# A change to a kernel

A Trainium2 kernel in raw Bass. Each change is traced through the code before it is run; then its result is given, and at the end why.

## The inputs

From the reference program:

~~~python
kernel_name = 'mk_decoder_postln_d2_seqx_r4_8d17c4'
~~~

The reference program's inputs, by name, type and shape:

~~~text
x: float32 [8, 256, 256]
ctx_768: float32 [8, 256, 192]
mask_BxS_bf1: bool [8, 256]
mask_BxS2_bf1: bool [8, 256]
L0_attn_in_proj_w: float32 [1024, 256]
L0_attn_conv_w: float32 [512, 1, 4]
L0_attn_conv_b: float32 [512]
L0_attn_x_proj_w: float32 [33, 512]
L0_attn_dt_proj_w: float32 [512, 1]
L0_attn_dt_proj_b: float32 [512]
L0_attn_A_log: float32 [512, 16]
L0_attn_D: float32 [512]
L0_attn_out_proj_w: float32 [256, 512]
L0_xattn_Wq: float32 [256, 512]
L0_xattn_Wk: float32 [192, 512]
L0_xattn_Wv: float32 [192, 512]
L0_xattn_Wo: float32 [512, 256]
L0_xattn_bo: float32 [256]
L0_ffn_gate_w: float32 [16, 256]
L0_ffn_w1: float32 [16, 256, 1024]
L0_ffn_w2: float32 [16, 1024, 256]
L1_attn_ln1_scale: float32 [256]
L1_attn_ln1_bias: float32 [256]
L1_attn_wq: float32 [256, 16, 16]
L1_attn_wk: float32 [256, 16, 16]
L1_attn_wv: float32 [256, 16, 16]
L1_attn_wo: float32 [16, 16, 256]
L1_attn_ln2_scale: float32 [256]
L1_attn_ln2_bias: float32 [256]
L1_attn_w1: float32 [256, 1024]
L1_attn_b1: float32 [1024]
L1_attn_w2: float32 [1024, 256]
L1_attn_b2: float32 [256]
L1_xattn_Wq: float32 [256, 128]
L1_xattn_Wk: float32 [192, 128]
L1_xattn_Wv: float32 [192, 256]
L1_xattn_W_film_in: float32 [256, 512]
L1_xattn_b_film_in: float32 [512]
L1_xattn_W_film_out: float32 [256, 512]
L1_xattn_b_film_out: float32 [512]
L1_xattn_g_norm_in: float32 [256]
L1_xattn_b_norm_in: float32 [256]
L1_xattn_g_norm_out: float32 [256]
L1_xattn_b_norm_out: float32 [256]
L1_xattn_g_ffn: float32 [256]
L1_xattn_b_ffn: float32 [256]
L1_xattn_W1: float32 [256, 1024]
L1_xattn_b1: float32 [1024]
L1_xattn_W2: float32 [1024, 256]
L1_xattn_b2: float32 [256]
L1_xattn_log_dt: float32 [256]
L1_xattn_A_re: float32 [256, 64]
L1_xattn_A_im: float32 [256, 64]
L1_xattn_C_re: float32 [256, 64]
L1_xattn_C_im: float32 [256, 64]
L1_xattn_D_skip: float32 [256]
L1_xattn_mod_gate: float32 []
L1_ffn_w_q: float32 [256, 2048]
L1_ffn_bn_gamma: float32 [2048]
L1_ffn_bn_beta: float32 [2048]
L1_ffn_keys: float32 [8, 64, 2, 128]
L1_ffn_down_embed: float32 [4096, 256]
L1_ffn_up_embed: float32 [4096, 256]
~~~

## The kernel

This version passes the check below. Parts that the changes do not touch are left out, as marked.

~~~python
from contextlib import ExitStack, contextmanager
import numpy as np
import concourse.bass as bass
from concourse import mybir
P = 128
B, S, D = 8, 256, 256
T = B * S
NT = T // P
KD = D // P
G4 = 512
F32 = mybir.dt.float32
BF16 = mybir.dt.bfloat16
# ... lines 13 to 21 left out
        self.eng, self.sem, self.n, self.base = eng, sem, 0, 0
    def link(self, ins):
        self.n += 1
        ins.then_inc(self.sem, 1)
        self.eng.wait_ge(self.sem, self.base + self.n)
# ... lines 27 to 40 left out
class Stage:
# ... lines 42 to 49 left out
    def sb(self, name, shape, dt=F32):
        return self.ctx.enter_context(self.nc.sbuf_tensor(f"{self.name}_{name}", shape, dt))
    def ps(self, name, shape, dt=F32):
        return self.ctx.enter_context(self.nc.psum_tensor(f"{self.name}_{name}", shape, dt))
    def sem(self, name):
        self.semaphores.append(self.nc.alloc_semaphore(f"{self.name}_{name}"))
        return self.semaphores[-1]
    def block(self):
        return self.nc.Block(f"{self.name}_block")
class Loads:
# ... lines 60 to 67 left out
    def wait(self, eng):
        eng.wait_ge(self.loaded, 16 * len(self.pairs))
class Inputs:
    def __init__(self, nc, name):
        self.nc, self.name, self.buffers, self.pairs = nc, name, ExitStack(), []
    def sb(self, name, shape, dt=F32):
        return self.buffers.enter_context(self.nc.sbuf_tensor(f"{self.name}_{name}", shape, dt, side="right"))
    def ready(self):
        self.loads = Loads(self.nc, f"{self.name}_inputs", self.pairs)
# ... lines 77 to 84 left out
def stage_load(nc, io, X, XT, ident, with_x):
    loads = [(XT[:], io["xT"].rearrange("(k p) t -> p k t", p=P)), (ident[:], io["ident"])]
    loads = Loads(nc, "first", loads + ([load_tokens(io, X)] if with_x else []))
# ... lines 88 to 104 left out
def products(nc, name, jobs, loads, dve_only=False, ahead=(), beside=None, evictor_needs=(), follow=None, joined=()):
# ... lines 106 to 178 left out
def finish_norm(nc, name, X, XT, ident, residual, total=None, base=None, out=None, also=None, eps=EPS5,
# ... lines 180 to 183 left out
    RB, LAG = 4, 3
    with Stage(nc, name) as st:
        R = st.ps("R", [P, RB, 512])
        TP = st.ps("TP", [P, 2, 512])
# ... lines 188 to 272 left out
        self.x, self.out, self.ident = x, out, ident
# ... lines 274 to 283 left out
        ch = Chain(v, self.chain)
# ... lines 285 to 302 left out
def norm_only(nc, name, x, out, XT, ident, base=None, eps=EPS5, scale=None, bias=None, loads=None, ahead=(),
              store=None):
    with Stage(nc, name) as st:
        TP = st.ps("TP", [P, 4, 512])
# ... lines 307 to 319 left out
        with st.block() as block:
# ... lines 321 to 376 left out
            def _(act):
                if loads:
                    loads.wait(act)
                for g in range(NT // GT + 1):
# ... lines 381 to 384 left out
                    if g and XT is not None:
                        for t in range((g - 1) * GT, g * GT):
                            act.wait_ge(turned, t + 1)
                            tok = slice(t * P, (t + 1) * P)
                            if scale is None:
                                act.activation(XT[:, :, tok], TP[:, t % 4, 0:D].rearrange("p (k n) -> p k n", k=KD),
                                               ACT.Copy).then_inc(turned_read, 1)
# ... lines 392 to 396 left out
DI, DS, DC = 512, 16, 4
NBC = 2 * DS + 1
NCH = DI // P
# ... lines 400 to 405 left out
def stage_mamba(nc, io, X, XT, ident, KF, inputs):
    with ExitStack() as outer:
        U = outer.enter_context(nc.sbuf_tensor("mamba_U", [P, NPASS, HALF], F32))
        WO = outer.enter_context(nc.sbuf_tensor("mamba_WO", [P, NCH, D], F32))
        with Stage(nc, "mamba") as st:
# ... lines 411 to 413 left out
            CW = st.sb("CW", [P, NCH, DC])
# ... lines 415 to 419 left out
            with Stage(nc, "mamba_in") as s2:
# ... lines 421 to 446 left out
                with s2.block() as block:
                    @block.sync
                    def _(sp):
# ... lines 450 to 453 left out
                        sp.dma_start(CW[:], io["L0_attn_conv_w"].rearrange("(k p) o n -> p k (o n)", p=P)).then_inc(loaded, 16)
# ... lines 455 to 462 left out
                        x_load.wait(sp)
# ... lines 464 to 525 left out
                    def _(v):
# ... lines 527 to 540 left out
                        for g in range(NG):
                            for c in range(NCH):
# ... lines 543 to 550 left out
                                v.sem_inc(u_read, 1)
# ... lines 552 to 560 left out
            with Stage(nc, "scan") as s3:
# ... lines 562 to 572 left out
                YL = s3.sb("YL", [P, 2, DI])
# ... lines 574 to 576 left out
                TP = s3.ps("TP", [P, SLOTS, DI])
# ... lines 578 to 613 left out
                with s3.block() as block:
                    @block.sync
                    def _(sp):
                        sp.wait_ge(rows_written, 16 * NG)
                        for r in range(NROW):
# ... lines 619 to 621 left out
                            sp.dma_start(BS[:, r % ROWS, :], brows[s:s + 1, g * G4:(g + 1) * G4].to_broadcast([P, G4])).then_inc(b_loaded[r % ROWS], 16)
# ... lines 623 to 680 left out
                    def _(act):
# ... lines 682 to 696 left out
                        def keep(g, tb):
# ... lines 698 to 700 left out
                            act.activation(YS[:, tb, :], YT[:, tb, :], ACT.Copy).then_inc(y_copied, 1)
                        act.wait_ge(c_turned, 1)
                        act.activation(CT[:], TP[:, 0, :].rearrange("p (t s) -> p t s", s=2 * DS)[:, :, DS:], ACT.Copy).then_inc(c_copied, 1)
# ... lines 704 to 790 left out
def stage_xattn(nc, io, X, XT, ident, KF, inputs):
    with Stage(nc, "xa") as st:
# ... lines 793 to 795 left out
        with Stage(nc, "xb") as s1:
            KT = s1.sb("KT", [P, NIN, T])
            V = s1.sb("V", [P, NT, INNER])
            CT, WQ, WK, WV = inputs.CT, inputs.WQ, inputs.WK, inputs.WV
# ... lines 800 to 824 left out
def attention(nc, ident, QT, KT, V, X, BO, out_loads):
    NU = B * NIN
    SCALE = float(DH) ** -0.5
    with Stage(nc, "attn") as st:
# ... lines 829 to 833 left out
        SC = st.ps("SC", [P, 2, 4, S])
        TP = st.ps("TP", [P, 2, 2, S])
# ... lines 836 to 847 left out
        with st.block() as block:
# ... lines 849 to 889 left out
            def _(act):
# ... lines 891 to 898 left out
                def out_copy(m):
                    act.wait_ge(out_ready, m + 1)
                    b, c = m // NIN, m % NIN
                    act.activation(QT[:, c, b * S:(b + 1) * S], OT[:, m % 2, 0:S], ACT.Copy).then_inc(out_copied, 1)
                exps(0)
                for m in range(NU):
# ... lines 905 to 909 left out
                    act.activation(PT[:, m % 2, 0], TP[:, 0], ACT.Copy).then_inc(turned_act, 1)
# ... lines 911 to 914 left out
            def _(pool):
                HALVES = NU // NT
                out_loads.wait(pool)
                for m in range(NU):
# ... lines 919 to 923 left out
                    part = slice(m % HALVES * (D // HALVES), (m % HALVES + 1) * (D // HALVES))
# ... lines 925 to 951 left out
HC_ = CAP // 2
# ... lines 953 to 955 left out
NF = 2 * 2
# ... lines 957 to 961 left out
class ContextProducts:
    RING = 4
    def __init__(self, nc, st, io, tables):
        self.io = io
# ... lines 966 to 972 left out
        self.loads = Loads(nc, "context", load_context(io, self.CT) + load_split(self.WK, io["L1_xattn_Wk"]) + load_split(self.WV, io["L1_xattn_Wv"]))
# ... lines 974 to 977 left out
    def tensor(self, pe):
        self.loads.wait(pe)
# ... lines 980 to 1002 left out
class S4dTables:
    def __init__(self, keep, st, io):
        self.io = io
# ... lines 1006 to 1058 left out
    def exponents(self, v):
        ch = self.small = Chain(v, self.small_chain)
# ... lines 1061 to 1072 left out
        v.tensor_tensor(W[:, 1:4, :], W[:, 1:4, :], W[:, 4:7, :], ALU.subtract).then_inc(self.exponents_ready, 1)
# ... lines 1074 to 1079 left out
        ch = self.small
# ... lines 1081 to 1102 left out
    def gpsimd_program(self, pool):
        ch = Chain(pool, self.pool_chain)
        def wide(x):
            return x.rearrange("p (d o) -> p d o", o=1).to_broadcast([P, D, LO])
        for n, x in enumerate((self.UU, self.U2, self.VV)):
# ... lines 1108 to 1110 left out
            pool.tensor_tensor(x[:], x[:], self.TT[:], ALU.subtract).then_inc(self.fraction_ready, 1)
# ... lines 1112 to 1141 left out
def moe_route(nc, io, X, XT, ident, TO, FROM, WT, dispatch, first_loads, tables):
    with Stage(nc, "route") as st:
# ... lines 1144 to 1179 left out
        with st.block() as block:
# ... lines 1181 to 1216 left out
            def _(v):
# ... lines 1218 to 1241 left out
                v.sem_inc(onehot_ready, 1)
# ... lines 1243 to 1272 left out
def moe_experts(nc, io, ident, dispatch, answers, kernel, tables, context, W1, W2, first_loads):
# ... lines 1274 to 1279 left out
    with Stage(nc, "experts") as st:
# ... lines 1281 to 1286 left out
        TP = st.ps("TP", [P, 512])
        HP = st.ps("HP", [P, 4, 512])
        YT = st.ps("YT", [P, 512])
        YP = st.ps("YP", [HC_, 2, D])
# ... lines 1291 to 1302 left out
        y_ready = st.sem("y_ready")
# ... lines 1304 to 1306 left out
        with st.block() as block:
            @block.sync
            def _(sp):
# ... lines 1310 to 1312 left out
                for e in range(NE):
                    if e >= 2:
                        sp.wait_ge(y_ready, e - 1)
# ... lines 1316 to 1337 left out
            def _(pe):
# ... lines 1339 to 1366 left out
                for e in range(NE):
                    if e >= 2:
                        pe.wait_ge(w_loaded[e % 2], 32 * (e // 2))
                    else:
                        first_loads.wait(pe)
# ... lines 1372 to 1396 left out
                    ins.then_inc(y_ready, 1)
# ... lines 1398 to 1401 left out
            def _(act):
                for e in range(NE):
                    for q in (0, 2):
                        act.wait_ge(hid_ready, 4 * e + q + 1)
                        if e >= 2:
                            act.wait_ge(y_ready, e - 1)
                        out, hid = relu_out(e, q)
                        act.activation(out, hid, ACT.Relu).then_inc(relu_act, 1)
                    act.wait_ge(y_ready, e + 1)
                    if e >= 2:
                        act.wait_ge(y_turned, e - 1)
                    act.activation(YS[:, e % 2].rearrange("p k n -> p (k n)"), YT[:, 0:KD * CAP], ACT.Copy).then_inc(ys_copied, 1)
                    tables.scalar_step(act, e + 1)
            @block.vector
            def _(v):
# ... lines 1417 to 1421 left out
                def answers_out(e):
# ... lines 1423 to 1425 left out
                    v.tensor_copy(YE[:, e % 2], YP[:]).then_inc(y_copied, 1)
# ... lines 1427 to 1430 left out
                for e in range(NE):
                    for q in (1, 3):
                        v.wait_ge(hid_ready, 4 * e + q + 1)
                        if e >= 2:
                            v.wait_ge(y_ready, e - 1)
# ... lines 1436 to 1450 left out
LHC = LH // LC
# ... lines 1452 to 1456 left out
def mlp(nc, name, XT, W1, B1, HT, func, loads, base, B2, ahead):
    with Stage(nc, name) as st:
# ... lines 1459 to 1462 left out
        with st.block() as block:
            @block.tensor
            def _(pe):
                loads.wait(pe)
# ... lines 1467 to 1477 left out
            def _(pool):
                loads.wait(pool)
                add_row(pool, base, B2)
            @block.scalar
            def _(act):
                loads.wait(act)
# ... lines 1484 to 1494 left out
        self.X = X
# ... lines 1496 to 1505 left out
def combine_norms(nc, name, late, X1, XT, ident, GA, ones, rest, scale, bias, loads, ahead):
    GROUPS = (slice(0, 2), slice(2, 6), slice(6, 10), slice(10, 14), slice(14, 16))
    NG = len(GROUPS)
    X, MV, RS, NB = late.X, late.MV, late.RS, late.NB
    with Stage(nc, name) as st:
        TP = st.ps("TP", [P, 4, 512])
# ... lines 1512 to 1524 left out
        with st.block() as block:
# ... lines 1526 to 1539 left out
            def _(v):
                ch = Chain(v, dve_chain)
                for g in range(NG + 1):
# ... lines 1543 to 1555 left out
                    if g:
# ... lines 1557 to 1560 left out
                        for t in tiles(g - 1):
                            v.tensor_scalar(X1[:, t, :], X[:, t, :], MV[:, t, 0:1], RS[:, 1, t:t + 1], ALU.subtract, ALU.mult).then_inc(normed, 1)
# ... lines 1563 to 1573 left out
            def _(act):
                loads.wait(act)
# ... lines 1576 to 1586 left out
def stage_performer(nc, io, X, XT, ident, KF, inputs):
    with Stage(nc, "pf") as st:
        LN = st.sb("LN", [P, 4, KD])
# ... lines 1590 to 1595 left out
        mlp_loads = Loads(nc, "pfmlp", [(W1[:], io["L1_attn_w1"].rearrange("(k p) n -> p k n", p=P)), (B1[:], io["L1_attn_b1"]),
                                        (W2[:], io["L1_attn_w2"].rearrange("(k p) n -> p k n", p=P)), (B2[:], io["L1_attn_b2"])])
        with Stage(nc, "pg") as s1:
# ... lines 1599 to 1602 left out
            WQ = s1.sb("WQ", [P, KD, LQ * P])
# ... lines 1604 to 1609 left out
            loads = Loads(nc, "pfproj", [(WQ[:], io["L1_attn_wq"].rearrange("(k p) n -> p k n", p=P)),
# ... lines 1611 to 1617 left out
            combine_norms(nc, "pfln1", late, X1, XT, ident, GA, VA[:].rearrange("p t h d -> p (t h) d")[:, :, LD:2 * LD], inputs, scale=LN[:, 0, :], bias=LN[:, 1, :],
                          loads=Loads(nc, "pfln1", [(LN[:], io["L1_attn_ln"])]), ahead=[loads])
# ... lines 1620 to 1657 left out
def turn_tiles(nc, name, Y, YT, ident):
    with Stage(nc, name) as st:
        TP = st.ps("TP", [P, 4, 512])
        turned = st.sem("turned")
        read = st.sem("read")
        with st.block() as block:
# ... lines 1664 to 1672 left out
            def _(act):
                for t in range(NT):
                    act.wait_ge(turned, t + 1)
                    act.activation(YT[:, :, t * P:(t + 1) * P], TP[:, t % 4, 0:D].rearrange("p (k n) -> p k n", k=KD), ACT.Copy).then_inc(read, 1)
def performer_core(nc, ident, QT, KT, VA, MASK, AO):
    NU = B * LC
    HALF = LHC // 2
    with Stage(nc, "pfcore") as st:
# ... lines 1681 to 1683 left out
        SC = st.ps("SC", [P, LHC, 512])
        OP = st.ps("OP", [P, 2, 512])
        TP = st.ps("TP", [P, 2, 512])
# ... lines 1687 to 1695 left out
        with st.block() as block:
# ... lines 1697 to 1738 left out
            def _(act):
                def rest(m):
# ... lines 1741 to 1743 left out
                    act.activation(A[:, m % 2, HALF:LHC].rearrange("p h a q -> p h (a q)"), SC[:, HALF:LHC, 0:3 * P], ACT.Copy).then_inc(rest_copied, 1)
                def out_copy(m):
# ... lines 1746 to 1748 left out
                    act.activation(OS[:, m % 2, :], OP[:, m % 2, 0:S], ACT.Copy).then_inc(out_copied, 1)
# ... lines 1750 to 1762 left out
            def _(v):
                ch = Chain(v, dve_chain)
                def norm(m):
                    b, c = m // LC, m % LC
                    v.wait_ge(turned, m + 1)
                    tp = TP[:, m % 2, 0:S].rearrange("p (a h d) -> p a h d", a=2, h=LHC)
# ... lines 1769 to 1773 left out
                    v.tensor_tensor(heads[:, :, :, c % PAR, :],
                                    tp[:, :, :, 0:LD], RD[:].rearrange("p a (h o) -> p a h o", o=1).to_broadcast([P, 2, LHC, LD]),
                                    ALU.mult).then_inc(normed, 1)
                for m in range(NU):
# ... lines 1778 to 1780 left out
                    v.tensor_tensor(A[:, m % 2, 0:HALF].rearrange("p h a q -> p h (a q)"), SC[:, 0:HALF, 0:3 * P],
                                    MASK[:].rearrange("p (o a) q -> p o (a q)", o=1).to_broadcast([P, HALF, 3 * P]), ALU.mult).then_inc(masked, 1)
                    if m >= 3:
                        norm(m - 3)
                for m in range(NU - 3, NU):
                    norm(m)
# ... lines 1787 to 1798 stand in the diff
        B2 = st.sb("B2", [P, D])
        LN = st.sb("LN", [P, 2, KD])
        GB = st.sb("GB", [P, 2, D])
        mlp_loads = Loads(nc, "s4mlp", [(LN[:], io["L1_xattn_ffn_ln"]), (W1, io["L1_xattn_W1"].rearrange("(k p) n -> p k n", p=P)),
                                        (B1[:], io["L1_xattn_b1"]), (W2, io["L1_xattn_W2"].rearrange("(k p) n -> p k n", p=P)),
                                        (B2[:], io["L1_xattn_b2"]), (GB[:], io["L1_xattn_norm_out"])])
        with Stage(nc, "s4c") as s0:
# ... lines 1806 to 1814 stand in the diff
            mlp(nc, "s4mlp", XT, W1, B1, HT, ACT.Gelu, mlp_loads, Z, B2, next_inputs.loads)
            finish_gram(nc, "s4end", X, Z, XT, ident, FO, next_inputs.GS, mlp_product(HT, W2), GB, mlp_loads)
    return next_inputs
def topk_inputs(nc, io):
# ... lines 1819 to 1822 left out
    x.M8 = x.sb("M8", [P, T], U8)
    x.TM8 = x.sb("TM8", [P, NT], U8)
# ... lines 1825 to 1832 stand in the diff
        WI = st.sb("WI", [P, 2, KD, 2 * D])
        BI = st.sb("BI", [1, 2, 2 * D])
# ... lines 1835 to 1837 left out
        for n, name in enumerate(("in", "out")):
            film_pairs += [(WI[:, n], io["L1_xattn_W_film_" + name].rearrange("(k p) n -> p k n", p=P)),
                           (BI[:, n, :], io["L1_xattn_b_film_" + name])]
        film_loads = Loads(nc, "film", film_pairs)
        WQ, KT, V, M8, TM8 = inputs.WQ, inputs.KT, inputs.V, inputs.M8, inputs.TM8
# ... lines 1843 to 1846 left out
        SS = st.sb("SS", [P, RB, XH, S])
        WW = st.sb("WW", [P, 2, XH, S])
        DG = st.sb("DG", [P, XH, P])
        AT = st.sb("AT", [P, 2, 2, P])
        MX = st.sb("MX", [P, 2, XH, TOPK])
        MJ = st.sb("MJ", [P, XH, TOPK])
# ... lines 1853 to 1858 stand in the diff
        queries_ready = st.sem("queries_ready")
        queries_read = st.sem("queries_read")
# ... lines 1861 to 1865 left out
        scores_read = st.sem("scores_read")
# ... lines 1867 to 1879 left out
        pooled_read = st.sem("pooled_read")
        film_ready = st.sem("film_ready")
# ... lines 1882 to 1889 stand in the diff
                film_loads.issue(sp)
                conv_loads.issue(sp)
            @block.tensor
            def _(pe):
                def queries(g):
                    if g >= 2:
                        pe.wait_ge(queries_read, g - 1)
# ... lines 1897 to 1906 stand in the diff
                        ins = pe.matmul(SC[:, h, 0:S], QT[r, n * P:(n + 1) * P], KT[r, b * S:(b + 1) * S], start=True, stop=True,
                                        tile_position=(h * XD, 0))
                    ins.then_inc(scores_ready, 1)
                def turn(n):
                    pe.wait_ge(probs_ready, n + 1)
                    pe.wait_ge(scale_ready, n + 1)
                    if n >= 2:
                        pe.wait_ge(pooled_read, n - 1)
                    for k in range(2):
                        for h in range(XH):
                            ins = pe.matmul(TP[:, n % 2, 0, k * P:(k + 1) * P], SS[:, n % RB, h, k * P:(k + 1) * P], DG[:, h, :],
# ... lines 1918 to 1926 left out
                def film(n, i):
                    pe.wait_ge(pooled_read, n + 1)
                    if n == 0:
                        pe.wait_ge(queries_read, T // G4)
# ... lines 1931 to 1937 stand in the diff
                scores(0)
                queries(1)
# ... lines 1940 to 1942 left out
                film_loads.wait(pe)
                for n in range(NT + 1):
# ... lines 1945 to 1949 left out
                        turn(n - 1)
                    if 2 <= n < NT:
# ... lines 1952 to 1957 stand in the diff
            def _(pool):
                ch = Chain(pool, pool_chain)
                inputs.loads.wait(pool)
                def mask(n):
                    b = n // 2
                    if n % 2 == 0:
                        ch.link(pool.tensor_scalar(MB[:, b % 2], M8[:, b * S:(b + 1) * S], -MASKED, MASKED, ALU.mult, ALU.add))
                    pool.wait_ge(scores_read, n + 1)
                    pool.tensor_tensor(SS[:, n % RB], SS[:, n % RB], MB[:, b % 2].rearrange("p (o q) -> p o q", o=1).to_broadcast([P, XH, S]),
                                       ALU.add).then_inc(masked, 1)
                def selected(n):
                    pool.wait_ge(exps_ready, n + 1)
                    pool.tensor_tensor(SS[:, n % RB], SS[:, n % RB], WW[:, n % 2], ALU.subtract).then_inc(probs_ready, 1)
                def film(n):
                    pool.wait_ge(applied, n + 1)
                    ch.link(pool.tensor_tensor(Z[:, n, :], Z[:, n, :], GB[:, 0, :], ALU.mult))
                    ch.link(pool.tensor_tensor(Z[:, n, :], Z[:, n, :], GB[:, 1, :], ALU.add))
# ... lines 1975 to 1980 stand in the diff
                for n in range(NT + 2):
                    if 1 <= n <= NT:
                        selected(n - 1)
                    if n >= 2:
# ... lines 1985 to 1990 stand in the diff
                    act.wait_ge(queries_ready, g + 1)
                    act.activation(QT[:, g * G4:(g + 1) * G4], FP[:, g % 2, :], ACT.Copy).then_inc(queries_read, 1)
                def scale(n):
                    act.wait_ge(scores_ready, n + 1)
                    if n >= RB:
                        act.wait_ge(turned, n - RB + 1)
                    act.activation(SS[:, n % RB], SC[:, :, 0:S], ACT.Copy, scale=float(XD) ** -0.5).then_inc(scores_read, 1)
                def exp_all(n):
                    act.wait_ge(first_struck, n + 1)
                    act.activation(NM[:, n % 2, :], MX[:, n % 2, :, 0], ACT.Copy, scale=-1.0).then_inc(shift_ready, 1)
                    act.wait_ge(shift_ready, n + 1)
                    for h in range(XH):
                        act.activation(SS[:, n % RB, h, :], SS[:, n % RB, h, :], ACT.Exp, bias=NM[:, n % 2, h:h + 1])
# ... lines 2004 to 2013 left out
                def diagonal(n):
# ... lines 2015 to 2017 left out
                    for h in range(XH):
                        ins = act.activation(DG[:, h, :], ident[:, 0:P], ACT.Copy, scale=SM[:, n % 2, h:h + 1])
                    ins.then_inc(scale_ready, 1)
                def apply(n):
                    if n == 0:
                        act.wait_ge(norm_ready, 1)
                    act.activation(Z[:, n, :], X[:, n, :], ACT.Identity, scale=RS[:, n:n + 1], bias=NB[:, n:n + 1]).then_inc(applied, 1)
                def film(n):
                    act.wait_ge(film_ready, 2 * n + 1)
                    if n >= 2:
                        act.wait_ge(updated, n - 1)
                    act.activation(FI[:, n % 2, 0:D], FP[:, 0, 0:D], ACT.Identity, scale=GATE[:], bias=ident[:, ONES:ONES + 1])
                    act.activation(FI[:, n % 2, D:2 * D], FP[:, 0, D:2 * D], ACT.Copy, scale=GATE[:]).then_inc(film_in_read, 1)
                def film_out(n):
                    act.wait_ge(film_ready, 2 * n + 2)
                    act.activation(FO[:, n, :], FP[:, 1, :], ACT.Copy, scale=GATE[:]).then_inc(film_out_read, 1)
                def turned_out(n):
                    act.wait_ge(turned, n + 1)
# ... lines 2036 to 2042 stand in the diff
                act.wait_ge(stats_ready, 1)
                act.activation(RS[:], MV[:, :, 1], ACT.Sqrt, bias=ident[:, EPS5:EPS5 + 1]).then_inc(std_ready, 1)
# ... lines 2045 to 2047 left out
                film_loads.wait(act)
                for n in range(NT + 2):
# ... lines 2050 to 2061 left out
                    if n < NT:
                        sums(n)
                    if n >= 2:
# ... lines 2065 to 2070 stand in the diff
                def norm_stats():
                    for t in range(NT):
                        ins = v.bn_stats(raw[:, t, :], X[:, t, :])
# ... lines 2074 to 2082 left out
                def inverse(n):
                    v.wait_ge(sums_ready, n + 1)
                    ch.link(v.reciprocal(SM[:, n % 2, :], SM[:, n % 2, :]))
                    v.scalar_tensor_tensor(SM[:, n % 2, :], SM[:, n % 2, :], 1.0 / XH, TM8[:, n:n + 1].to_broadcast([P, XH]),
                                           ALU.mult, ALU.mult).then_inc(inverse_ready, 1)
                inputs.loads.wait(v)
# ... lines 2089 to 2091 left out
                for n in range(NT):
# ... lines 2093 to 2097 left out
                    for r in range(LAST + 1):
# ... lines 2099 to 2115 left out
                        for i, pair in enumerate(PAIRS):
# ... lines 2117 to 2124 left out
                            elif r == 0 and i:
                                ins.then_inc(first_struck, 1)
                            else:
# ... lines 2128 to 2145 stand in the diff
        shift_ready = st.sem("shift_ready")
        y_ready = st.sem("y_ready")
        y_read = st.sem("y_read")
# ... lines 2149 to 2152 left out
        turned_read = st.sem("turned_read")
        dve_chain = st.sem("dve_chain")
        pool_chain = st.sem("pool_chain")
# ... lines 2156 to 2161 stand in the diff
            def _(sp):
# ... lines 2163 to 2184 stand in the diff
                        j, t = 2 * m + a, tile_of(m, a)
                        pe.wait_ge(normed, j + 1)
                        if j >= 2:
                            pe.wait_ge(turned_read, j - 1)
# ... lines 2189 to 2199 stand in the diff
                turn(2 * NP - 2)
                turn(2 * NP - 1)
            @block.gpsimd
            def _(pool):
                ch = Chain(pool, pool_chain)
# ... lines 2205 to 2225 stand in the diff
                def std(m):
                    act.wait_ge(stats_ready, m + 1)
                    act.activation(RS[:, m], MV[:, m, :, 1], ACT.Sqrt, bias=ident[:, EPS5:EPS5 + 1]).then_inc(std_ready, 1)
                def turned_out(m):
                    for a in range(2):
                        j, t = 2 * m + a, tile_of(m, a)
                        act.wait_ge(turned, j + 1)
                        for k in range(KD):
                            ins = act.activation(XT[:, k, t * P:(t + 1) * P], TP[:, j % 2, k * P:(k + 1) * P], ACT.Identity,
                                                 scale=LN[:, 0, k:k + 1], bias=LN[:, 1, k:k + 1])
                        ins.then_inc(turned_read, 1)
                for pr in range(NP):
# ... lines 2238 to 2241 left out
                    std(2 * pr + 1)
                turned_out(2 * NP - 2)
                turned_out(2 * NP - 1)
# ... lines 2245 to 2258 stand in the diff
                    pr, h = divmod(m, 2)
                    v.wait_ge(y_ready, m + 1)
                    z = tiles(Z, pr)[:, :, h, :]
                    fo = tiles(FO, pr)[:, :, h, :]
                    v.scalar_tensor_tensor(z, fo[:, :, 0:D], 1.0, YP[:, h], ALU.add, ALU.mult).then_inc(y_read, 1)
# ... lines 2264 to 2266 left out
                    for a in range(2):
                        ins = v.bn_stats(raw[:, m, a, :], Z[:, tile_of(m, a), :])
# ... lines 2269 to 2272 left out
                def apply(m):
                    v.wait_ge(stats_ready, m + 1)
                    v.wait_ge(std_ready, m + 1)
                    ch.link(v.reciprocal(RS[:, m], RS[:, m]))
                    for a in range(2):
# ... lines 2278 to 2292 stand in the diff
HK = PH * PK
J2 = NK // 2
GW_ = D + 2
# ... lines 2296 to 2300 left out
def stage_peer(nc, io, X, XT, ident, KF, inputs):
    with Stage(nc, "pe") as st:
# ... lines 2303 to 2307 left out
        peer_sides(nc, XT, ident, SV, IV, expert_loads, inputs)
        inputs.free()
# ... lines 2310 to 2321 left out
def finish_gram(nc, name, X, Z, XT, ident, XC, GS, residual, affine, needs):
    LATE = 4
    with Stage(nc, name) as st:
        R = st.ps("R", [P, 2, 512])
        TP = st.ps("TP", [P, 2, 512])
# ... lines 2327 to 2351 left out
        with st.block() as block:
            @block.tensor
            def _(pe):
# ... lines 2355 to 2373 left out
                needs.wait(pe)
# ... lines 2375 to 2385 left out
            def _(v):
                ch = Chain(v, dve_chain)
                def total(t):
                    v.wait_ge(residual_ready, t + 1)
                    v.tensor_tensor(Z[:, t, :], R[:, t % 2, 0:D], Z[:, t, :], ALU.add).then_inc(residual_read, 1)
# ... lines 2391 to 2393 left out
                def norm(t):
# ... lines 2395 to 2397 left out
                    v.tensor_scalar(Z[:, t, :], Z[:, t, :], MV[:, 0, t, 0:1], RS[:, 0, t:t + 1], ALU.subtract, ALU.mult).then_inc(normed, 1)
# ... lines 2399 to 2403 left out
                def norm2(t):
# ... lines 2405 to 2407 left out
                    v.tensor_scalar(X[:, t, :], X[:, t, :], MV[:, 1, t, 0:1], RS[:, 1, t:t + 1], ALU.subtract, ALU.mult).then_inc(normed2, 1)
# ... lines 2409 to 2418 left out
            def _(pool):
                ch = Chain(pool, pool_chain)
                needs.wait(pool)
                pool.memset(XC[:, :, D:GW_], 1.0).then_inc(ones_ready, 1)
                for t in range(NT + 4):
                    if t < NT:
                        pool.wait_ge(normed, t + 1)
                        ch.link(pool.tensor_tensor(Z[:, t, :], Z[:, t, :], affine[:, 0, :], ALU.mult))
                        pool.tensor_tensor(Z[:, t, :], Z[:, t, :], affine[:, 1, :], ALU.add).then_inc(affine_done, 1)
                    u = t - 4
                    if u >= 0:
# ... lines 2430 to 2432 left out
                        pool.tensor_tensor(XC[:, u, 0:D], X[:, u, :], ROW[:], ALU.subtract).then_inc(centered, 1)
            @block.scalar
            def _(act):
                for t in range(NT + 4):
# ... lines 2437 to 2443 left out
                    if u >= 0:
                        act.wait_ge(turned, u + 1)
                        act.activation(XT[:, :, u * P:(u + 1) * P], TP[:, u % 2, 0:D].rearrange("p (k n) -> p k n", k=KD),
                                       ACT.Copy).then_inc(turned_read, 1)
                        if u == 0:
                            act.wait_ge(row_ready, 1)
                            act.activation(ROW[:], RP[:, 0:D], ACT.Copy, scale=1.0 / P).then_inc(row_copied, 1)
# ... lines 2451 to 2454 left out
def peer_sides(nc, XT, ident, SV, IV, expert_loads, inputs):
# ... lines 2456 to 2462 left out
    with Stage(nc, "sides") as st:
        WQ, WQT, KEYS, BN, SPLIT, GS = inputs.WQ, inputs.WQT, inputs.KEYS, inputs.BN, inputs.SPLIT, inputs.GS
# ... lines 2465 to 2483 left out
        TP = st.ps("TP", [P, KD, CK])
# ... lines 2485 to 2509 left out
        with st.block() as block:
# ... lines 2511 to 2514 left out
            def _(pe):
# ... lines 2516 to 2557 left out
                inputs.loads.wait(pe)
# ... lines 2559 to 2573 left out
            def _(act):
# ... lines 2575 to 2577 left out
                def copies(g):
# ... lines 2579 to 2582 left out
                    act.activation(BH[0:3, 0, :], BP[0:3, 0:CK], ACT.Copy).then_inc(bias_copied, 1)
                    act.wait_ge(folded, g + 1)
                    act.activation(WT_[:, g % 2], WTP[:], ACT.Copy).then_inc(folded_copied, 1)
                    act.wait_ge(rest_ready, g + 1)
                    act.activation(BH[0:3, 1, :], BX[0:3, :], ACT.Copy).then_inc(rest_copied, 1)
                    act.wait_ge(turned, g + 1)
                    act.activation(WP[:, :, g * CK:(g + 1) * CK], TP[:], ACT.Copy).then_inc(turned_copied, 1)
# ... lines 2590 to 2593 left out
            def _(v):
# ... lines 2595 to 2608 left out
                def scales(g):
# ... lines 2610 to 2614 left out
                    v.tensor_tensor(SHIFT[:, cs(g)], BN[:, 1, cs(g)], MEAN[:, cs(g)], ALU.subtract).then_inc(affine_ready, 1)
# ... lines 2616 to 2634 left out
                inputs.loads.wait(v)
# ... lines 2636 to 2656 left out
            def _(pool):
                def scale_keys(g):
                    pool.wait_ge(affine_ready, 2 * g + 2)
                    pool.tensor_copy(T3[:, cs(g), :], SHIFT[:, cs(g)].rearrange("p (c o) -> p c o", o=1).to_broadcast([P, CG, 3])).then_inc(shift_ready, 1)
# ... lines 2661 to 2668 left out
                inputs.loads.wait(pool)
# ... lines 2670 to 2676 left out
def peer_experts(nc, io, X, XT, ident, SV, IV, DOWN, UP, expert_loads):
# ... lines 2678 to 2680 left out
    NP = J2 // 2
# ... lines 2682 to 2692 left out
    with Stage(nc, "ex") as st:
# ... lines 2694 to 2728 left out
        with st.block() as block:
# ... lines 2730 to 2734 left out
            def _(pe):
# ... lines 2736 to 2770 left out
                expert_loads.wait(pe)
# ... lines 2772 to 2789 left out
            def _(act):
                for b in range(NB):
                    for q in range(NP):
# ... lines 2793 to 2800 left out
                        if q == TURN_AT * PU + PU - 1:
                            n = turn_place(b, 0)
                            act.wait_ge(hidden, n + 1)
                            act.activation(KEYS[:, b % 2, 0:2, :], HP[:, n % 2], ACT.Copy).then_inc(hidden_read, 1)
                            act.wait_ge(hidden, n + 2)
                            act.activation(KEYS[:, b % 2, 2, :], HP[:, (n + 1) % 2, 0, :], ACT.Copy).then_inc(hidden_read, 1)
# ... lines 2807 to 2824 left out
            def _(v):
# ... lines 2826 to 2843 left out
                def pick(b, a):
# ... lines 2845 to 2852 left out
                    if a == TB - 1:
                        v.tensor_tensor(PR[:], TV[:], TV[:, :, 0:1].to_broadcast([P, N, PK]), ALU.subtract).then_inc(picked, 1)
# ... lines 2855 to 2876 left out
                def probabilities(b):
# ... lines 2878 to 2885 left out
                    v.tensor_tensor(DUP[:, 2, :, 1, :], pr, h16, ALU.subtract).then_inc(arranged, 1)
# ... lines 2887 to 2914 left out
FIRST_INPUTS = {stage_xattn: xattn_inputs, stage_s4d: topk_inputs, stage_peer: sides_inputs}
# ... lines 2916 to 2921 left out
def build(nc, io, out, stages=None):
    io = dict(io)
    io["topk_keys"] = nc.dram_tensor("topk_keys", (P, T), F32).ap()
    io["topk_values"] = nc.dram_tensor("topk_values", (P, NT, D), F32).ap()
    with nc.sbuf_tensor("X", [P, NT, D], F32) as X, nc.sbuf_tensor("XT", [P, KD, T], F32) as XT, \
            nc.sbuf_tensor("ident", [P, NI], F32) as ident, ExitStack() as until_peer:
        KF = until_peer.enter_context(nc.sbuf_tensor("KF", [P, NF, D], F32))
# ... lines 2929 to 2932 left out
        inputs = None
        for stage in stages:
            if stage is stage_peer:
                until_peer.close()
            if inputs is None and stage in FIRST_INPUTS:
                inputs = FIRST_INPUTS[stage](nc, io)
                issue_inputs(nc, inputs)
            inputs = stage(nc, io, X, XT, ident, KF, inputs)
# ... lines 2941 to 2951 left out
def layouts(inputs):
    a = {k: np.asarray(v) for k, v in inputs.items()}
    io = {}
# ... lines 2955 to 3003 left out
    forward = np.stack([np.cos(angle).reshape(S, 2, P), -np.sin(angle).reshape(S, 2, P)], axis=2).reshape(S, NF, P)
# ... lines 3005 to 3023 left out
    io = {name: nc.dram_tensor(f"in_{name}", a.shape, mybir.dt.from_np(a.dtype), kind="ExternalInput").ap()
          for name, a in arrays.items()}
# ... lines 3026 to 3029 left out
~~~

## The check

Each version is built for the chip and then run in the instruction-level simulator with its race detector on. The run must end, and the outputs must be finite and agree with the reference within bounds. A version can fail by a data race, a semaphore race, a deadlock, NaN or inf, wrong values, a read of memory that it has not written, or a refusal by the build. The simulator fills memory that was never written with NaN and refuses most reads of bytes that still belong to an earlier tile.

## Change 1, to the kernel above

~~~diff
--- before.py
+++ after.py
@@ -1787,12 +1787,14 @@
 XH, XD = 4, 32
 TOPK = 32
 MASKED, TAKEN = -3e38, -3.4e38
+CTR = 4
 def stage_s4d(nc, io, X, XT, ident, KF, inputs):
     with Stage(nc, "s4") as st:
         Z = st.sb("Z", [P, NT, D])
         FO = st.sb("FO", [P, NT, 2 * D])
         CW = st.sb("CW", [P, 2 * KD * HID])
-        CTT = CW[:].rearrange("p (k t) -> p k t", k=KD)
+        CTT = CW[:, 0:CTR * KD * P].rearrange("p (k t) -> p k t", k=KD)
+        XS = CW[:, CTR * KD * P:].rearrange("p (b q d) -> p b q d", q=NF, d=D)
         W1 = CW[:, 0:KD * HID].rearrange("p (k n) -> p k n", k=KD)
         W2 = CW[:, KD * HID:2 * KD * HID].rearrange("p (c d) -> p c d", c=NHID)
         B1 = st.sb("B1", [P, 1, NHID])
@@ -1806,9 +1808,12 @@
             DFT = s0.sb("DFT", [P, 2, NF, P])
             INV = s0.sb("INV", [P, NF, 2, P])
             SK = s0.sb("SK", [P, D])
+            YF2 = s0.sb("YF", [P, NF // 2, 2, 2, D])
+            pairs_in_XT = XT[:].rearrange("p f (r c b d) -> p r f c b d", r=2, c=2, b=2)
+            YF = [pairs_in_XT[:, 0], pairs_in_XT[:, 1], YF2[:]]
             conv_loads = Loads(nc, "cv", [(DFT[:], io["dft"]), (INV[:], io["dft_inverse"]), (SK[:], io["L1_xattn_D_skip"])])
-            topk_attention(nc, io, X, XT, ident, CTT, Z, FO, conv_loads, inputs)
-            s4d_convolve(nc, DFT, INV, SK, KF, X, Z, FO, XT, ident, LN, conv_loads, mlp_loads)
+            topk_attention(nc, io, X, XT, ident, CTT, XS, Z, FO, DFT, SK, KF, YF, conv_loads, inputs)
+            s4d_convolve(nc, DFT, INV, KF, YF, X, Z, FO, XT, ident, LN, mlp_loads)
         with Stage(nc, "s6") as s1:
             HT = s1.sb("HT", [P, NHID, T])
             next_inputs = sides_inputs(nc, io)
@@ -1825,8 +1830,9 @@
     x.pairs = [(x.WQ[:], io["L1_xattn_Wq"].rearrange("(k p) n -> p k n", p=P)), (x.KT[:], io["topk_keys"]), (x.V[:], io["topk_values"]),
                (x.M8[:], io["vision_mask"]), (x.TM8[:], io["text_mask"])]
     return x.ready()
-def topk_attention(nc, io, X, XT, ident, CTT, Z, FO, conv_loads, inputs):
-    RB = 3
+def topk_attention(nc, io, X, XT, ident, CTT, XS, Z, FO, DFT, SK, KF, YF, conv_loads, inputs):
+    RB, XB = 3, 3
+    DFT_LAG, PROD_LAG, SKIP_AT = 3, 5, 2
     with Stage(nc, "tk") as st:
         QT = st.sb("QT", [P, T])
         MB = st.sb("MB", [P, 2, S])
@@ -1853,6 +1859,7 @@
         NM = st.sb("NM", [P, 2, XH])
         SM = st.sb("SM", [P, 2, XH])
         FI = st.sb("FI", [P, 2, 2 * D])
+        PA = st.sb("PA", [P, 2, NF // 2, D])
         SC = st.ps("SC", [P, XH, 512])
         TP = st.ps("TP", [P, 2, 2, D])
         FP = st.ps("FP", [P, 2, 2 * D])
@@ -1882,8 +1889,13 @@
         film_in_read = st.sem("film_in_read")
         film_out_read = st.sem("film_out_read")
         updated = st.sem("updated")
+        spectrum_ready = st.sem("spectrum_ready")
+        spectrum_read = st.sem("spectrum_read")
+        multiplied = st.sem("multiplied")
         pool_chain = st.sem("pool_chain")
         dve_chain = st.sem("dve_chain")
+        def half_at(n, lag):
+            return n - lag if 0 <= n - lag < 2 * (B - 2) else None
         with st.block() as block:
             @block.sync
             def _(sp):
@@ -1897,10 +1909,22 @@
                     for k in range(KD):
                         ins = pe.matmul(FP[:, g % 2, :], WQ[:, k, :], XT[:, k, g * G4:(g + 1) * G4], start=(k == 0), stop=(k == KD - 1))
                     ins.then_inc(queries_ready, 1)
+                def transform(i):
+                    b, ft = divmod(i, 2)
+                    if i == 0:
+                        conv_loads.wait(pe)
+                    pe.wait_ge(updated, 2 * b + 2)
+                    pe.wait_ge(scores_read, i + DFT_LAG + 3)
+                    for q in (2 * ft, 2 * ft + 1):
+                        for h in range(2):
+                            ins = pe.matmul(SC[:, q, S:S + D], DFT[:, h, q, :], Z[:, 2 * b + h, :], start=(h == 0), stop=(h == 1))
+                    ins.then_inc(spectrum_ready, 1)
                 def scores(n):
                     pe.wait_ge(queries_read, n // 4 + 1)
                     if n:
                         pe.wait_ge(scores_read, n)
+                    if half_at(n - 3, DFT_LAG) is not None:
+                        pe.wait_ge(spectrum_read, half_at(n - 3, DFT_LAG) + 1)
                     b = n // 2
                     for h in range(XH):
                         r = slice(h * XD, (h + 1) * XD)
@@ -1931,7 +1955,7 @@
                     else:
                         pe.wait_ge(film_out_read if i else film_in_read, n)
                     for k in range(KD):
-                        pe.matmul(FP[:, i, :], CTT[:, k, n * P:(n + 1) * P], WI[:, i, k, :], start=(k == 0), stop=False)
+                        pe.matmul(FP[:, i, :], CTT[:, k, n % CTR * P:(n % CTR + 1) * P], WI[:, i, k, :], start=(k == 0), stop=False)
                     add_bias(pe, ident, FP[:, i, :], BI[:, i, :]).then_inc(film_ready, 1)
                 inputs.loads.wait(pe)
                 queries(0)
@@ -1952,6 +1976,8 @@
                         film(n - 2, 1)
                     if n:
                         pool_context(n - 1)
+                        if half_at(n, DFT_LAG) is not None:
+                            transform(half_at(n, DFT_LAG))
                         film(n - 1, 0)
                 film(NT - 1, 1)
             @block.gpsimd
@@ -1975,6 +2001,21 @@
                     pool.wait_ge(film_in_read, n + 1)
                     ch.link(pool.tensor_tensor(Z[:, n, :], Z[:, n, :], FI[:, n % 2, 0:D], ALU.mult))
                     pool.tensor_tensor(Z[:, n, :], Z[:, n, :], FI[:, n % 2, D:2 * D], ALU.add).then_inc(updated, 1)
+                def spectra(x):
+                    return x.rearrange("p (f c) d -> p f c d", c=2)
+                def skip():
+                    conv_loads.wait(pool)
+                    real = spectra(KF[:])[:, :, 0, :]
+                    ch.link(pool.tensor_tensor(real, real, SK[:].rearrange("p (o d) -> p o d", o=1).to_broadcast([P, NF // 2, D]), ALU.add))
+                def multiply(i):
+                    b, part = divmod(i, 2)
+                    pool.wait_ge(spectrum_read, 2 * b + 2)
+                    x, k = spectra(XS[:, b % XB]), spectra(KF[:])
+                    y = YF[b // 2][:, :, part, b % 2, :]
+                    pool.tensor_tensor(PA[:, 0], x[:, :, 0, :], k[:, :, part, :], ALU.mult)
+                    ch.link(pool.tensor_tensor(PA[:, 1], x[:, :, 1, :], k[:, :, 1 - part, :], ALU.mult))
+                    ch.link(pool.tensor_tensor(y, PA[:, 0], PA[:, 1], ALU.add if part else ALU.subtract))
+                    pool.sem_inc(multiplied, 1)
                 mask(0)
                 mask(1)
                 film_loads.wait(pool)
@@ -1985,6 +2026,10 @@
                         film(n - 2)
                     if n + 2 < NT:
                         mask(n + 2)
+                    if n == SKIP_AT:
+                        skip()
+                    if half_at(n, PROD_LAG) is not None:
+                        multiply(half_at(n, PROD_LAG))
             @block.scalar
             def _(act):
                 def queries(g):
@@ -2036,7 +2081,13 @@
                     act.activation(AT[:, n % 2], TP[:, n % 2, 0, :].rearrange("p (k q) -> p k q", k=2), ACT.Copy).then_inc(turned_read, 1)
                 def pooled_out(n):
                     act.wait_ge(pooled, n + 1)
-                    act.activation(CTT[:, :, n * P:(n + 1) * P], TP[:, n % 2, 1, :].rearrange("p (c q) -> p c q", c=KD), ACT.Copy).then_inc(pooled_read, 1)
+                    act.activation(CTT[:, :, n % CTR * P:(n % CTR + 1) * P], TP[:, n % 2, 1, :].rearrange("p (c q) -> p c q", c=KD), ACT.Copy).then_inc(pooled_read, 1)
+                def spectrum_out(i):
+                    b, ft = divmod(i, 2)
+                    act.wait_ge(spectrum_ready, i + 1)
+                    if b >= XB:
+                        act.wait_ge(multiplied, 2 * (b - XB) + 2)
+                    act.activation(XS[:, b % XB, 2 * ft:2 * ft + 2, :], SC[:, 2 * ft:2 * ft + 2, S:S + D], ACT.Copy).then_inc(spectrum_read, 1)
                 queries(0)
                 scale(0)
                 queries(1)
@@ -2065,6 +2116,8 @@
                         film_out(n - 2)
                     if 1 <= n <= NT:
                         pooled_out(n - 1)
+                    if half_at(n, DFT_LAG) is not None:
+                        spectrum_out(half_at(n, DFT_LAG))
             @block.vector
             def _(v):
                 ch = Chain(v, dve_chain)
@@ -2128,18 +2181,17 @@
                                 struck[i] = ch.mark(ins)
                 inverse(NT - 1)
     inputs.free()
-def s4d_convolve(nc, DFT, INV, SK, KF, X, Z, FO, XT, ident, LN, loads, next_loads):
+def s4d_convolve(nc, DFT, INV, KF, YF, X, Z, FO, XT, ident, LN, next_loads):
     NP = B // 2
     with Stage(nc, "cv") as st:
         MM = st.sb("MM", [P, 2, 4, 2, D])
-        YF = st.sb("YF", [P, 2, NF, 2, D])
+        YL = st.sb("YL", [P, NF // 2, 2, 2, D])
         raw = st.sb("raw", [P, 2 * NP, 2, 6])
         MV = st.sb("MV", [P, 2 * NP, 2, 2])
         RS = st.sb("RS", [P, 2 * NP, 2])
         XF = st.ps("XF", [P, NF, 2, D])
         YP = st.ps("YP", [P, 2, 2, D])
         TP = st.ps("TP", [P, 2, 512])
-        skip_ready = st.sem("skip_ready")
         xf_ready = st.sem("xf_ready")
         prod_ready = st.sem("prod_ready")
         prod_used = st.sem("prod_used")
@@ -2156,6 +2208,8 @@
         with st.block() as block:
             def tiles(buf, pr):
                 return buf[:, 4 * pr:4 * pr + 4, :].rearrange("p (b h) d -> p b h d", h=2)
+            def pair_of(pr):
+                return YF[pr] if pr < NP - 1 else YL[:]
             def tile_of(m, a):
                 return m // 2 * 4 + 2 * a + m % 2
             @block.sync
@@ -2163,22 +2217,20 @@
                 next_loads.issue(sp)
             @block.tensor
             def _(pe):
-                loads.wait(pe)
                 def forward(pr):
                     for ft in range(2):
                         for q in (2 * ft, 2 * ft + 1):
-                            if pr:
-                                pe.wait_ge(prod_ready, 2 * (pr - 1) + ft + 1)
                             for h in range(2):
                                 ins = pe.matmul(XF[:, q], DFT[:, h, q, :], tiles(Z, pr)[:, :, h, :], start=(h == 0), stop=(h == 1))
                         ins.then_inc(xf_ready, 1)
                 def inverse(pr):
-                    pe.wait_ge(prod_used, 2 * (pr + 1))
+                    if pr == NP - 1:
+                        pe.wait_ge(prod_used, 2)
                     for h in range(2):
                         if pr:
                             pe.wait_ge(y_read, 2 * (pr - 1) + h + 1)
                         for q in range(NF):
-                            ins = pe.matmul(YP[:, h], INV[:, q, h, :], YF[:, pr % 2, q], start=(q == 0), stop=(q == NF - 1))
+                            ins = pe.matmul(YP[:, h], INV[:, q, h, :], pair_of(pr)[:, q // 2, q % 2], start=(q == 0), stop=(q == NF - 1))
                         ins.then_inc(y_ready, 1)
                 def turn(m):
                     for a in range(2):
@@ -2189,11 +2241,10 @@
                         for k in range(KD):
                             ins = pe.transpose(TP[:, j % 2, k * P:(k + 1) * P], FO[:, t, k * P:(k + 1) * P], ident[:, 0:P])
                         ins.then_inc(turned, 1)
-                forward(0)
                 for pr in range(NP):
-                    if pr + 1 < NP:
-                        forward(pr + 1)
                     inverse(pr)
+                    if pr == 0:
+                        forward(NP - 1)
                     if pr:
                         turn(2 * pr - 2)
                         turn(2 * pr - 1)
@@ -2205,21 +2256,14 @@
                 def shift(pr):
                     part = FO[:, 4 * pr:4 * pr + 4, D:2 * D]
                     pool.tensor_tensor(part, part, X[:, 4 * pr:4 * pr + 4, :], ALU.add).then_inc(shift_ready, 1)
-                loads.wait(pool)
-                real = KF[:].rearrange("p (f c) d -> p f c d", c=2)[:, :, 0, :]
-                pool.tensor_tensor(real, real, SK[:].rearrange("p (o d) -> p o d", o=1).to_broadcast([P, NF // 2, D]),
-                                   ALU.add).then_inc(skip_ready, 1)
                 shift(0)
-                for pr in range(NP):
-                    if pr >= 2:
-                        pool.wait_ge(y_ready, 2 * (pr - 1))
-                    for ft in range(2):
-                        n = 2 * pr + ft
-                        pool.wait_ge(prod_ready, n + 1)
-                        ch.link(pool.tensor_tensor(YF[:, pr % 2, 2 * ft], MM[:, n % 2, 0], MM[:, n % 2, 1], ALU.subtract))
-                        pool.tensor_tensor(YF[:, pr % 2, 2 * ft + 1], MM[:, n % 2, 2], MM[:, n % 2, 3], ALU.add).then_inc(prod_used, 1)
-                    if pr + 1 < NP:
-                        shift(pr + 1)
+                shift(1)
+                for ft in range(2):
+                    pool.wait_ge(prod_ready, ft + 1)
+                    ch.link(pool.tensor_tensor(YL[:, ft, 0], MM[:, ft, 0], MM[:, ft, 1], ALU.subtract))
+                    pool.tensor_tensor(YL[:, ft, 1], MM[:, ft, 2], MM[:, ft, 3], ALU.add).then_inc(prod_used, 1)
+                shift(2)
+                shift(3)
             @block.scalar
             def _(act):
                 next_loads.wait(act)
@@ -2245,14 +2289,11 @@
             @block.vector
             def _(v):
                 ch = Chain(v, dve_chain)
-                def multiply(pr):
+                def multiply():
                     for ft in range(2):
-                        n = 2 * pr + ft
-                        v.wait_ge(xf_ready, n + 1)
-                        if n >= 2:
-                            v.wait_ge(prod_used, n - 1)
+                        v.wait_ge(xf_ready, ft + 1)
                         for i, (x, k) in enumerate(((0, 0), (1, 1), (0, 1), (1, 0))):
-                            ins = v.tensor_tensor(MM[:, n % 2, i], XF[:, 2 * ft + x],
+                            ins = v.tensor_tensor(MM[:, ft, i], XF[:, 2 * ft + x],
                                                   KF[:, 2 * ft + k:2 * ft + k + 1, :].to_broadcast([P, 2, D]), ALU.mult)
                         ins.then_inc(prod_ready, 1)
                 def film(m):
@@ -2278,15 +2319,13 @@
                         t = tile_of(m, a)
                         v.tensor_scalar(FO[:, t, 0:D], Z[:, t, :], MV[:, m, a, 0:1], RS[:, m, a:a + 1],
                                         ALU.subtract, ALU.mult).then_inc(normed, 1)
-                v.wait_ge(skip_ready, 1)
-                multiply(0)
                 for pr in range(NP):
-                    if pr + 1 < NP:
-                        multiply(pr + 1)
                     for m in (2 * pr, 2 * pr + 1):
                         film(m)
                         if m:
                             apply(m - 1)
+                        if m == 1:
+                            multiply()
                 apply(2 * NP - 1)
 PH, PK, NK = 8, 8, 64
 NC_ = 2 * PH
~~~

### Trace

1. The diff, in order:
 - s4d: CTR = 4. CW splits into a CTT ring and XS. YF2 is new in s4c, and YF aliases XT twice. The signatures change.
 - topk setup: XB = 3, DFT_LAG = 3, PROD_LAG = 5, SKIP_AT = 2. PA is new, with semaphores spectrum_ready, spectrum_read and multiplied, and `half_at`.
 - topk PE: `transform(i)` writes SC[:, q, 256:512]. `scores` gains a wait. `film` reads the ring. The call sits at `if n:`.
 - topk Pool: `skip` (KF in place) and `multiply(i)`, which writes YF.
 - topk ACT: `pooled_out` uses the ring, and `spectrum_out(i)` writes XS.
 - convolve: skip_ready, the loads waits and the ring YF go. YL holds the last pair. `forward` runs only for pair NP-1, and `shift` and `multiply` are reordered.

2. Shapes. T = 2048 and NT = 16. The old CTT filled CW as KD*T = 4096 elements. The ring takes 4*2*128 = 1024 and XS the remaining 3072 = 3*4*256, which matches XB = 3. XT's free axis 2048 = 2*2*2*256. `pairs_in_XT[:, r]` is [P, 2, 2, 2, 256], the shape of YF2. `b // 2` for b = 0..5 selects YF[0..2]. All closed.

3. Space. YF2 adds 8 KiB and PA 4 KiB during topk. In the convolve stage YF2 plus YL equals the old 16 KiB YF. Printed topk tiles in KiB: X 16, XT 16, KF 4, Z 16, FO 32, CW 16, B2 1, GB 2, DFT 4, INV 4, SK 1, YF2 8, QT 8, MB 2, WI 8, BI 4, SS 12, WW 8, DG 2, AT 2, MX 1, MJ 0.5, FI 4, PA 4, plus inputs of about 27 (V 16, KT 8, M8 2, WQ 1). That is about 202.5 against roughly 208. The sizes of ident and a few tiles are left out, so the total cannot be formed; nothing printed exceeds the limit.

4. Does YF in XT overwrite query input still to be read? `multiply(0)` writes XT columns 0..255 after `pool.wait_ge(spectrum_read, 2 * b + 2)`. PE issues `transform(0)` at n = 3, after `film(0, 0)` at n = 1, which has `pe.wait_ge(queries_read, T // G4)`, all four groups. Those copies follow the query matmuls' completion, so every XT read is finished. Closed by that wait.

5. SC banks. SC is [P, 4, 512], one 2 KiB bank per q. `transform` writes columns 256..511 of the banks whose columns 0..255 ACT reads in `scale`. The Trainium skill's PSUM page makes a TensorE write against a ScalarE read of one bank and quadrant a collision even at disjoint columns, so a semaphore must keep them apart. `pe.wait_ge(scores_read, i + DFT_LAG + 3)` requires the reads of tiles 0..i+5. The next tile m = i+6 waits through `half_at(n - 3, DFT_LAG)` = m-6 = i for spectrum_read i+1. So the intended order is scores(i+5) read, transform(i), spectrum_out(i), scores(i+6). Separation holds wherever both waits can be met.

6. Counts of that wait. scores_read is raised once per tile by `scale(n)`: `act.activation(SS[:, n % RB], SC[:, :, 0:S], ACT.Copy, ...).then_inc(scores_read, 1)`. The consumers `mask(n)` (n+1) and `scores(n)` (n) agree with one increment per tile, so the final value is NT = 16.
 - i = 0, n = 3: wait 6.
 - i = 5, n = 8: wait 11.
 - i = 10, n = 13: wait 16, just reachable.
 - i = 11, n = 14: wait 11 + 3 + 3 = 17.

7. Is i = 11 really called? `half_at(n, lag)` returns n - lag when 0 <= n - lag < 2 * (B - 2) = 12. PE's loop is `for n in range(NT + 1)`, so n = 14 gives 11, accepted. The call carries no cap, nor does the wait inside `transform`. Could some other increment supply the seventeenth? The scale calls in the loop are partly left out, but a tile 16 would need scores(16) to raise scores_ready to 17, reading QT beyond its 2048 columns. The printed protocol has 16 tiles and no second increment of scores_read. PE therefore stops at `transform(11)`.

8. Who follows? ACT at n = 14 runs `spectrum_out(11)`, waiting spectrum_ready 12, which only `transform(11)` supplies. Pool's `multiply(10)` waits spectrum_read 2*5+2 = 12 too. PE never issues film(13, 0), so film_in_read for that tile never rises and Pool cannot finish. No path frees PE.

9. Anything that fails earlier? Z for b is guarded by `pe.wait_ge(updated, 2 * b + 2)`. For b = 0 at n = 3, Pool's film(1) runs at Pool n = 3 and needs PE film(1, 0), issued at n = 2; no cycle. XS reuse at b = 3 waits multiplied 2, from multiply(1) at Pool n = 6, while spectrum_out(6) is at n = 9. DFT is covered by `conv_loads.wait(pe)` and SK by `conv_loads.wait(pool)`. The CTT ring at n reuses the slot of n-4, whose last reader film(n-4, 1) is issued at PE step n-2, before pool_context(n) at step n+1, on which `act.wait_ge(pooled, n + 1)` depends. Closed.

10. Pool arithmetic. In `multiply`, PA[:, 0] is written without a link, then PA[:, 1] with `ch.link`. All these ops span the same partitions, and the Trainium skill's tensor engine page gives GpSimd strict FIFO per Q7 core, so completion of the second on all cores covers the first. Part 0 gives re*re - im*im and part 1 gives re*im + im*re, as MM did. `pool.sem_inc(multiplied, 1)` follows a link's wait, so it signals completed data.

11. Convolve. `turn(0)` is issued after inverse(0) and inverse(1), and matmuls complete in program order, so ACT's XT writes follow both reads of XT-held spectra. YL is guarded by prod_used 2. PE issues `forward(NP - 1)` after inverse(0), and DVE calls `multiply()` at m = 1 after film(1), which on the printed lines needs only inverse(0)'s y_ready 2; no cycle. INV and DFT were waited for by PE in topk. This part closes but is not reached.

12. Weighing. The possible space shortfall is unsupported by the printed sizes. The wait for scores_read 17 against a maximum of 16 is certain on every schedule and comes before any output is complete. The forecast is a hang of PE at transform(11), with ACT and Pool behind it.

Verdict before the run: it deadlocks (chance of passing: 4 in 100).

### Result

The version deadlocked.

~~~text
DeadlockException: Deadlock detected!
simulate(): machine quiescent with 26 timeline(s) still parked — deadlock:
  Core 0: PE is stuck at I-13408 (Matmult, kernel.py:1920): tk_scores_read (Sem116) is 16 and must be >= 17. Everything found on this core that adds to it has run; ACT I-14308 (Activation, kernel.py:2042) is the last in program order.
  Core
~~~

## Trying a fix

Steps 6 and 7 found it: PE's `tk_scores_read` is 16 and must be >= 17 at `transform(11)`. ACT I-14308 is its last adder; the message is cut after that. The wait must stop at `NT`, since no tile follows; dropping the half would lose its spectrum.

~~~diff
--- before.py
+++ after.py
@@ -1915,5 +1915,5 @@
                         conv_loads.wait(pe)
                     pe.wait_ge(updated, 2 * b + 2)
-                    pe.wait_ge(scores_read, i + DFT_LAG + 3)
+                    pe.wait_ge(scores_read, min(i + DFT_LAG + 3, NT))
                     for q in (2 * ft, 2 * ft + 1):
                         for h in range(2):
~~~

Only i = 11 changes, from 17 to 16, which still demands every score read. Banks 2 and 3 are free: `scores(15)` already waited for `spectrum_read` 10, covering `spectrum_out(9)`, while `spectrum_out(10)` reads banks 0 and 1. `multiply(11)` falls at Pool n = 16, within its loop. No space is added. The convolve stage now runs for the first time; its XT reuse and reordered waits close on the printed lines, but left-out lines there keep some risk. Chance of passing: 85 in 100.

The patched version passed the check.

The pass confirms that a wait of 16 ends the hang, and that the later stages hold in the simulator; the patched version was not run on a chip. The patch cures the fault: `transform(11)` still waits for every score read, and the first eleven transforms keep their old counts. It takes back no part of the change.

## Why change 1 failed

A wait for at least a count can end only if the increments reach that count; that they stop one short here follows from the code's counts and the message. Before the change, `pe.wait_ge(scores_read, n)` in `scores` asked for 15 at most, since n stops at 15.

A chip would hang too by the same arithmetic, and the Trainium skill's page on debugging hangs lists unsatisfiable waits as a cause (not run).

The trace in hindsight. The forecast of a hang was right; steps 6 and 7 decided it. The first run already settles the doubt of step 3: the version was built and ran as far as the hang, so its tiles fit, and the patch adds none. The pass of the patched version supports, in the simulator only, the bank order of step 5, the ring reuse of step 9 and the convolve order of step 11. Step 9 tried the `updated` wait only for b = 0. Step 11's claim that film(1) "needs only inverse(0)'s y_ready 2" rests on partly left-out lines of that `film`. The step also passes over `apply(0)`, which DVE runs between film(1) and `multiply()` and which waits for ACT's `std_ready`; ACT's loop there is partly left out. Step 7 also had some `scale` calls left out, and the message confirms its total.

To carry over. When a wait asks for a count formed from a loop index, evaluate the count at the last index for which the wait runs, and compare it with the total number of increments.
